# Two cross-attention layers, each followed by a mixture-of-experts feed-forward layer

A Trainium2 kernel in raw Bass, and a series of changes to it. Each change is traced through the code, then its result is given.

The kernel takes four batches of 512 queries through a cross-attention with 16 small heads, an expert layer, a second cross-attention and a second expert layer with shared experts. `phases` runs `first` for every batch and then `step_a` to `step_d`; each step works on a `new` batch and an `old` batch together, in four turns, `i` from 0 to 3. SP and the scalar queue load the inputs and stack the three bf16 parts of keys and queries into `kst` and `qst` by way of DRAM. The tensor engine fills eight PSUM banks, the scalar engine does exponentials and copies, the vector engine does maxima, normalisation and residuals, and the pool engine does some elementwise products. Order between engines comes only from counted semaphores, with `full` giving the count that frees a slot of a ring.

## The inputs

The reference program's inputs, by name, type and shape:

~~~text
x: float32 [4, 512, 128]
ctx_768: float32 [4, 154, 96]
L0_xattn_Wq: float32 [128, 128]
L0_xattn_bq: float32 [128]
L0_xattn_Wk: float32 [96, 128]
L0_xattn_bk: float32 [128]
L0_xattn_Wv: float32 [96, 128]
L0_xattn_bv: float32 [128]
L0_xattn_Wo: float32 [128, 128]
L0_xattn_bo: float32 [128]
L0_ffn_wg: float32 [128, 8]
L0_ffn_W: float32 [8, 128, 128]
L0_ffn_b: float32 [8, 128]
L1_xattn_Wq: float32 [128, 512]
L1_xattn_Wk: float32 [96, 512]
L1_xattn_Wv: float32 [96, 512]
L1_xattn_Wo: float32 [512, 128]
L1_xattn_bo: float32 [128]
L1_ffn_gate_w: float32 [16, 128]
L1_ffn_bias_e: float32 [16]
L1_ffn_up_w: float32 [16, 64, 128]
L1_ffn_down_w: float32 [16, 128, 64]
L1_ffn_shared_up: float32 [256, 128]
L1_ffn_shared_down: float32 [128, 256]
~~~

## The kernel

This version passes the check below. Parts that the changes do not touch are left out, as marked.

~~~python
from contextlib import ExitStack
import concourse.bass as bass
from concourse import mybir
ALU = mybir.AluOpType
ACT = mybir.ActivationFunctionType
AX = mybir.AxisListType.X
F32 = mybir.dt.float32
BF16 = mybir.dt.bfloat16
U32 = mybir.dt.uint32
P = 128
B = 4
NQ = 512
QT = NQ // P
NK = 154
DC = 96
D = 128
H0, HD0 = 16, 8
GH = 4
CH = 5
ROWS = GH * NK
PAIRS0 = H0 // 2
SCALE0 = HD0 ** -0.5
TERMS = [(0, 0), (0, 1), (0, 2), (1, 0), (1, 1), (2, 0)]
KR = len(TERMS) * 2 * HD0
KM = KR + 2
ODD = 52
PW = 3 * P
# ... lines 28 to 31 left out
FIRST = [128 * j // NK for j in range(CH)]
WIDE = [min(128 * j + 127, ROWS - 1) // NK - FIRST[j] + 1 for j in range(CH)]
E0 = 8
CAP = B * NQ // E0
E1 = 16
NG = 4
HT = 10
RT = 8
UPS = [[0, 1, 2], [3, 4, 5], [6, 7], [8, 9]]
PAD = -1.0e30
HIT = 1.0e30
EPS = 1e-5
def build(nc, x, ctx, wk0, bk0, wv0, bv0, wq0, bq0, wo0, bo0, wg, we, be,
          wq1, wk1, wv1, wo1, bo1, gate_w, bias_e, up_w, down_w, sup_w, sdown_w,
          cf, cb, kones, out):
    qd = nc.dram_tensor("q_parts", [3, P, B, NQ], BF16, kind="Internal").ap()
    kd = nc.dram_tensor("k_parts", [3, P, B, NK], BF16, kind="Internal").ap()
    es = ExitStack()
    with es:
        def sb(name, shape, dt=F32):
            return es.enter_context(nc.sbuf_tensor(name, shape, dt))
# ... lines 53 to 113 left out
        s1 = work[:, 0:2 * G1 * CH * P].rearrange("p (t c) -> p t c", t=2)
        pt1 = work[:, 2 * G1 * CH * P:].rearrange("p (t c) -> p t c", t=2)
        rec1 = sb("rec1", [P, G1, GH])
        ao1 = big[:, 14 * NQ:15 * NQ]
        aoT1 = big[:, 15 * NQ:16 * NQ].rearrange("p (c n) -> p c n", n=P)
        qr = work[:, 9 * NQ:10 * NQ]
        nat = work[:, 0:8 * NQ].rearrange("p (t n) -> p t n", n=NQ)
        nat_we = nat[:, 0:2, :].rearrange("p t (e h) -> p (t e) h", h=P)
        nat_up = nat[:, 2:4, :].rearrange("p t (e h) -> p (t e) h", h=P)
        nat_dn = nat[:, 4:6, :].rearrange("p t (e h) -> p (t e) h", h=P)
        nat_sup = nat[:, 6, 0:256].rearrange("p (t h) -> p t h", h=P)
        nat_sdn = nat[:, 6, 256:512].rearrange("p (t h) -> p t h", h=P)
        nat_gw = nat[0:E1, 7, 0:P]
# ... lines 127 to 148 left out
        gm = sb("gm", [P, QT, NG])
        ein = sb("ein", [P, QT, 20])
        cw = sb("cw", [P, QT, E1])
        ps = [es.enter_context(nc.psum_tensor(f"ps{n}", [P, 512], F32)) for n in range(8)]
        s = {n: es.enter_context(nc.semaphore(n)) for n in (
            "ld_ctx ld_x ld_cf ld_cb ld_b ld_w0 ld_w1 ld_nat ld_kones zeros padded ones_row kst_free "
            "ctxT_ps ctxT_in pads k0_ps k0_f k0_hi k0_r k0_mid k0_r2 k0_lo k_wr k_st k_st2 c_pad k1_ps k1_lo k1_hi "
            "ctx4_in v_ps0 v_ps1 v0_in v1_in v_ones wt_ps wt_in "
            "q0_ps q0_f q0_hi q0_r q0_mid q0_r2 q0_lo q_wr q_st "
            "a_mp a_mx a_mT a_negm a_nm_st a_s a_exp a_pv a_rec a_nrm a_at a_ate a_op "
            "b_lg b_c b_sh b_ex b_mask b_pre b_loc b_keep b_kT b_kTb b_kTf b_bc b_mx b_mm b_bias b_yT b_y d_yT d_y "
            "c_q1 c_q1e c_qk c_mx c_sub c_tr c_exp c_pv c_rec c_nrm c_at c_ate c_op "
            "d_lg d_ex d_c d_c3 d_cTp d_cT d_up d_cb d_r d_g d_h d_dn out_wr "
            "xb0 xb2 r0 r1 r2 r3").split()}
        for k in range(4):
            for n in ("ln_st", "ln_ag", "ln_ve", "ln_rs", "ln_xn", "ln_xT", "ln_T"):
                s[f"{n}{k}"] = es.enter_context(nc.semaphore(f"{n}{k}"))
        s["ln_Tf1"] = es.enter_context(nc.semaphore("ln_Tf1"))
        s["ln_Tf3"] = es.enter_context(nc.semaphore("ln_Tf3"))
        def full(b, per, n, ring):
            return b * per + max(n + 1 - ring, 0)
        def phases(eng, first, step_a, step_b, step_c, step_d):
            first(0)
            with eng.Fori(1, B) as b:
                first(b)
            for step in (step_a, step_b, step_c, step_d):
                for i in range(QT):
                    step(0, None, i)
                for i in range(QT):
                    step(1, 0, i)
                with eng.Fori(2, B) as b:
                    for i in range(QT):
                        step(b, b - 1, i)
                for i in range(QT):
                    step(None, B - 1, i)
        RESID = {1: ("r0", 1), 2: ("r1", QT), 3: ("r2", QT)}
        block = es.enter_context(nc.Block())
        @block.sync
        def _(sp):
            sp.dma_start(ctxa, ctx.rearrange("b k c -> k b c")[0:P]).then_inc(s["ld_ctx"], 16)
            sp.dma_start(ctxb, ctx.rearrange("b k c -> k b c")[P:NK]).then_inc(s["ld_ctx"], 16)
            sp.dma_start(cfs[:], cf).then_inc(s["ld_cf"], 16)
            sp.dma_start(xs[:], x.rearrange("b (t p) d -> p (b t) d", p=P)).then_inc(s["ld_x"], 16)
            for dst, src in ((bo0s, bo0), (bo1s, bo1), (biases, bias_e)):
                sp.dma_start(dst[:], src.partition_broadcast(P)).then_inc(s["ld_b"], 16)
            sp.dma_start(wq1s[:], wq1).then_inc(s["ld_w1"], 16)
            sp.dma_start(wk1s, wk1).then_inc(s["ld_w1"], 16)
            sp.dma_start(wv1s, wv1).then_inc(s["ld_w1"], 16)
            sp.dma_start(wo1s[:], wo1.rearrange("(c p) n -> p c n", p=P)).then_inc(s["ld_w1"], 16)
            for n, have in enumerate(("k0_hi", "k0_mid", "k0_lo")):
                sp.wait_ge(s[have], 1)
                sp.dma_start(kd[n], kp[:, n, :].rearrange("p (b k) -> p b k", b=B)).then_inc(s["k_wr"], 16)
            sp.wait_ge(s["zeros"], 1)
            sp.wait_ge(s["k_wr"], 48)
            for t, (_, part) in enumerate(TERMS):
                for a in range(2):
                    for odd in range(2):
                        at = (t * 2 + a) * HD0
                        o = odd * ODD + a * NK
                        src = kd[part].rearrange("(r o a d) b k -> o a d b r k", o=2, a=2, d=HD0)[odd, a]
                        for b in range(B // 2):
                            sp.dma_start(kst[at:at + HD0, b, odd:PAIRS0:2, o:o + NK],
                                         src[:, b]).then_inc(s["k_st"], 16)
            sp.dma_start(kst[KR:KM].rearrange("p b (r o) c -> p (b r) (o c)", o=2),
                         kones.bitcast(BF16).unsqueeze(1).broadcast_to([2, B * PAIRS0 // 2, 2 * PW])).then_inc(s["ld_kones"], 16)
            def first(b):
                for n, have in enumerate(("q0_hi", "q0_mid", "q0_lo")):
                    sp.wait_ge(s[have], b + 1)
                    sp.dma_start(qd[n][:, b, :], qp[:, n, :]).then_inc(s["q_wr"], 16)
                sp.wait_ge(s["q_wr"], 48 * b + 48)
                for t, (part, _) in enumerate(TERMS):
                    sp.dma_start(qst[16 * t:16 * t + 16, b, :, :],
                                 qd[part].rearrange("(r q) b n -> q b r n", q=16)[:, b]).then_inc(s["q_st"], 16)
            def step_a(new, old, i):
                if new is not None and i == QT - 1:
                    sp.wait_ge(s["a_negm"], new + 1)
                    for a in range(2):
                        sp.dma_start(qst[KR + a:KR + a + 1, new, :, :],
                                     negm[a:H0:2, :]).then_inc(s["a_nm_st"], 16)
            def nothing(new, old, i):
                pass
            def step_d(new, old, i):
                if old is not None and i == QT - 1:
                    sp.wait_ge(s["r3"], old + 1)
                    sp.dma_start(out.rearrange("(b t p) d -> b p t d", b=B, p=P)[old],
                                 xs[:].rearrange("p (b t) d -> p b t d", b=B)[:, old]).then_inc(s["out_wr"], 16)
# ... lines 235 to 237 left out
        def _(pool):
            nc.gpsimd.memset(keys[0:KM, :].bitcast(U32), 0).then_inc(s["zeros"], 1)
            nc.gpsimd.memset(k1[:], 0.0).then_inc(s["padded"], 1)
            pool.wait_ge(s["ld_cf"], 16)
            def ln(k, b):
                pool.wait_ge(s[f"ln_ve{k}"], b + 1)
                nc.gpsimd.tensor_tensor(rstd[:, b, :], ve[:, b, :], minus_half, ALU.pow).then_inc(s[f"ln_rs{k}"], 1)
            def add_bias(k, b, bias, done):
                pool.wait_ge(s[f"ln_xn{k}"], QT * b + QT)
                xb = xs[:].rearrange("p (b t) d -> p b t d", b=B)[:, b]
                nc.gpsimd.tensor_tensor(xb, xb, bias[:].unsqueeze(1).broadcast_to([P, QT, D]), ALU.add)\
                    .then_inc(s[done], 1)
            pool.wait_ge(s["ld_b"], 48)
            def first(b):
                ln(0, b)
                pool.wait_ge(s["q0_hi"], b + 1)
                nc.gpsimd.tensor_tensor(qr, qf, qp[:, 0, :], ALU.subtract).then_inc(s["q0_r"], 1)
                pool.wait_ge(s["q0_mid"], b + 1)
                pool.wait_ge(s["q_wr"], 48 * b)
                nc.gpsimd.tensor_tensor(qp[:, 2, :], qr, qp[:, 1, :], ALU.subtract).then_inc(s["q0_lo"], 1)
                add_bias(0, b, bo0s, "xb0")
            def step_a(new, old, i):
                pass
            def step_b(new, old, i):
                if new is not None and i == 0:
                    ln(1, new)
            def step_c(new, old, i):
                if new is not None and i == 0:
                    ln(2, new)
                    add_bias(2, new, bo1s, "xb2")
            def step_d(new, old, i):
                if old is not None:
                    for j in ([0] if i == 0 else []) + ([i + 1] if i + 1 < QT else []):
                        for t in UPS[j]:
                            pool.wait_ge(s["d_r"], HT * old + t + 1)
                            pool.wait_ge(s["d_dn"], HT * old)
                            if t < RT:
                                pool.wait_ge(s["d_g"], RT * old + t + 1)
                            nc.gpsimd.tensor_tensor(hh[:, t, :], gg[:, t % 4, :] if t < RT else rr[:, t % 5, :],
                                                    rr[:, t % 5, :], ALU.mult).then_inc(s["d_h"], 1)
                if new is not None and i == 0:
                    ln(3, new)
            phases(pool, first, step_a, step_b, step_c, step_d)
        @block.scalar
        def _(act):
            for dst, src in ((wk0s[0:DC], wk0), (wk0s[DC:DC + 1], bk0.unsqueeze(0)), (wq0s[:], wq0),
                             (bq0s[:], bq0.unsqueeze(1)), (wv0s[0:DC], wv0), (wv0s[DC:DC + 1], bv0.unsqueeze(0)),
                             (wo0s[:], wo0)):
                act.dma_start(dst, src).then_inc(s["ld_w0"], 16)
            act.dma_start(cbs[:], cb.bitcast(BF16)).then_inc(s["ld_cb"], 16)
            for dst, src in ((wgs[:], wg), (bes[:], be), (nat_we, we.rearrange("e f h -> f e h")),
                             (nat_up, up_w.rearrange("(t u) i h -> (u i) t h", u=2)),
# ... lines 290 to 292 left out
                             (nat_sdn, sdown_w.rearrange("d (t i) -> d t i", i=P)), (nat_gw, gate_w)):
                act.dma_start(dst, src).then_inc(s["ld_nat"], 16)
            for n in range(2):
                act.wait_ge(s["ctxT_ps"], n + 1)
                nc.scalar.activation(ctxT[0:DC, n * 2 * NK:(n + 1) * 2 * NK], ps[2 + n][0:DC, 0:2 * NK], ACT.Copy)\
                    .then_inc(s["ctxT_in"], 1)
            act.wait_ge(s["k0_f"], 2)
            nc.scalar.activation(kp[:, 0, :], kf, ACT.Copy).then_inc(s["k0_hi"], 1)
            act.wait_ge(s["k0_r"], 1)
            nc.scalar.activation(kp[:, 1, :], kr, ACT.Copy).then_inc(s["k0_mid"], 1)
            act.wait_ge(s["padded"], 1)
            for n in range(2 * PAIRS1):
                p, h = n // 2, n % 2
                act.wait_ge(s["k1_ps"], n + 1)
                nc.scalar.activation(k1[0:64, 2 * h:2 * h + 2, p, 0, :],
                                     ps[4 + n % 4][0:64, 0:2 * NK].rearrange("p (b k) -> p b k", b=2),
                                     ACT.Copy).then_inc(s["k1_lo"], 1)
            weights = [(weT[:, 0:4, :], 4), (weT[:, 4:8, :], 4), (upT[:, 0:4, :], 4), (upT[:, 4:8, :], 4),
                       (upT[:, 8:10, :], 2), (dnT[:, 0:4, :], 4), (dnT[:, 4:8, :], 4), (dnT[:, 8:10, :], 2)]
            for n, (dst, c) in enumerate(weights):
                act.wait_ge(s["wt_ps"], n + 1)
                nc.scalar.activation(dst, ps[2 + n % 2][:, 0:c * P].rearrange("p (t n) -> p t n", n=P), ACT.Copy)\
                    .then_inc(s["wt_in"], 1)
            act.wait_ge(s["wt_ps"], 9)
            nc.scalar.activation(gateT[:], ps[2][:, 0:E1], ACT.Copy).then_inc(s["wt_in"], 1)
            act.wait_ge(s["zeros"], 1)
            act.wait_ge(s["k_wr"], 48)
            for t, (_, part) in enumerate(TERMS):
                for a in range(2):
                    for odd in range(2):
                        at = (t * 2 + a) * HD0
                        o = odd * ODD + a * NK
                        src = kd[part].rearrange("(r o a d) b k -> o a d b r k", o=2, a=2, d=HD0)[odd, a]
                        for b in range(B // 2, B):
                            act.dma_start(kst[at:at + HD0, b, odd:PAIRS0:2, o:o + NK],
                                          src[:, b]).then_inc(s["k_st2"], 16)
            def lnT_out(k, b):
                act.wait_ge(s[f"ln_xT{k}"], b + 1)
                if k == 0:
                    act.wait_ge(s["q0_ps"], b)
                    nc.scalar.activation(lnTf[:], ps[0][:], ACT.Copy).then_inc(s["ln_T0"], 1)
                    return
                nc.scalar.activation(lnT[:, b, :], ps[0][:], ACT.Copy).then_inc(s[f"ln_T{k}"], 1)
                if k != 2:
                    act.wait_ge(s["b_lg" if k == 1 else "d_lg"], b)
                    nc.scalar.activation(lnTf[:], ps[0][:], ACT.Copy).then_inc(s[f"ln_Tf{k}"], 1)
            def first(b):
                lnT_out(0, b)
                act.wait_ge(s["q0_f"], b + 1)
                act.wait_ge(s["q_wr"], 48 * b)
                nc.scalar.activation(qp[:, 0, :], qf, ACT.Copy).then_inc(s["q0_hi"], 1)
                act.wait_ge(s["q0_r"], b + 1)
                nc.scalar.activation(qp[:, 1, :], qr, ACT.Copy).then_inc(s["q0_mid"], 1)
                act.wait_ge(s["v_ps1"], b + 1)
                for j in range(CH):
                    bank, at = ((6, 0), (6, 256), (7, 0), (7, 256), (6, 128))[j]
                    v = ps[bank][:, at:at + G1 * WIDE[j] * HD1].rearrange("p (g w d) -> p g w d", g=G1, w=WIDE[j])
                    for w in range(WIDE[j]):
                        nc.scalar.activation(v1[:, b, j, :, w, 0:HD1], v[:, :, w, :], ACT.Copy,
                                             scale=winmask[:, j, w:w + 1]).then_inc(s["v1_in"], 1)
            def step_a(new, old, i):
                if old is not None:
                    for n in range(CH * i, CH * i + CH):
                        act.wait_ge(s["a_s"], CH * 4 * old + n + 1)
                        act.wait_ge(s["a_pv"], full(old, CH * 4, n, 4))
                        nc.scalar.activation(pt0[:, n % 4, :], ps[4 + n % 2][:], ACT.Exp, scale=SCALE0)\
                            .then_inc(s["a_exp"], 1)
                    if i == QT - 1:
                        act.wait_ge(s["a_at"], old + 1)
                        nc.scalar.activation(aoT0[:], ps[1][:], ACT.Copy).then_inc(s["a_ate"], 1)
                if new is not None and i == QT - 1:
                    act.wait_ge(s["a_mT"], new + 1)
                    act.wait_ge(s["a_nm_st"], 32 * new)
                    nc.scalar.activation(negm[:], ps[0][0:H0, :], ACT.Copy, scale=-1.0).then_inc(s["a_negm"], 1)
            def step_b(new, old, i):
                if old is not None and i == QT - 1:
                    act.wait_ge(s["b_mm"], E0 * old + E0)
                    act.wait_ge(s["b_y"], old)
                    nc.scalar.activation(yT, ps[6][:], ACT.Copy).then_inc(s["b_yT"], 1)
                if new is None:
                    return
# ... lines 374 to 378 left out
                if i == 3:
                    act.wait_ge(s["b_kT"], new + 1)
                    kt = ps[0][0:E0, 0:256].bitcast(BF16)
                    nc.scalar.activation(cT[:, new, :], ps[0][:, 0:256].bitcast(BF16), ACT.Copy).then_inc(s["b_kTb"], 1)
                    act.wait_ge(s["b_bias"], new)
                    nc.scalar.activation(kTf[:], kt, ACT.Copy).then_inc(s["b_kTf"], 1)
            def step_c(new, old, i):
                def q1_out(b, i):
                    act.wait_ge(s["c_q1"], QT * b + i + 1)
                    act.wait_ge(s["c_qk"], 16 * b + 4 * i)
                    nc.scalar.activation(q1T.rearrange("p r n -> p (r n)"), ps[0][:], ACT.Copy).then_inc(s["c_q1e"], 1)
                def exps(b, i):
                    for u in range(3):
                        n = 3 * i + u
                        c = 512 if u < 2 else 256
                        act.wait_ge(s["c_tr"], 12 * b + n + 1)
                        act.wait_ge(s["c_pv"], full(b, 2 * QT, 2 * i + 1, 4))
                        nc.scalar.activation(pt1[:, i % 2, 512 * u:512 * u + c], ps[4 + n % 2][:, 0:c], ACT.Exp,
                                             scale=SCALE1).then_inc(s["c_exp"], 1)
                if old is not None:
# ... lines 399 to 404 left out
                    act.wait_ge(s["c_at"], QT * old + i + 1)
                    nc.scalar.activation(aoT1.rearrange("p c n -> p (c n)"), ps[1][:], ACT.Copy).then_inc(s["c_ate"], 1)
                    if i < QT - 2:
                        q1_out(old, i + 2)
                if new is not None and i == 0:
                    lnT_out(2, new)
            def step_d(new, old, i):
                if old is not None:
                    for j in ([0] if i == 0 else []) + ([i + 1] if i + 1 < QT else []):
                        for t in UPS[j]:
                            act.wait_ge(s["d_up"], HT * old + t + 1)
                            act.wait_ge(s["d_h"], full(old, HT, t, 5))
                            nc.scalar.activation(rr[:, t % 5, :], ps[2 + t % 2][:], ACT.Relu).then_inc(s["d_r"], 1)
                if old is not None and i == QT - 1:
                    act.wait_ge(s["d_dn"], HT * old + HT)
                    act.wait_ge(s["d_y"], old)
                    nc.scalar.activation(yT, ps[6][:], ACT.Copy).then_inc(s["d_yT"], 1)
                if new is not None:
                    if i == 0:
                        lnT_out(3, new)
                    if i == 1:
                        act.wait_ge(s["d_lg"], new + 1)
                        nc.scalar.activation(lex[:].rearrange("p t e -> p (t e)"), ps[0][:, 0:QT * E1], ACT.Exp,
                                             scale=-1.0).then_inc(s["d_ex"], 1)
                    if i == 3:
                        act.wait_ge(s["d_cTp"], new + 1)
                        nc.scalar.activation(cT[:, new, :], ps[0][:, 0:256].bitcast(BF16), ACT.Copy)\
                            .then_inc(s["d_cT"], 1)
            phases(act, first, step_a, step_b, step_c, step_d)
        @block.tensor
        def _(pe):
# ... lines 436 to 438 left out
            for b in range(B):
# ... lines 440 to 442 left out
                if b % 2:
                    last.then_inc(s["ctxT_ps"], 1)
            pe.wait_ge(s["ctxT_in"], 2)
            pe.wait_ge(s["ones_row"], 1)
            pe.wait_ge(s["ld_w0"], 112)
            for n in range(2):
                mm(ps[4 + n][:, 0:2 * NK], wk0s, ctxT[:, n * 2 * NK:(n + 1) * 2 * NK], start=True, stop=True)\
                    .then_inc(s["k0_ps"], 1)
            pe.wait_ge(s["ld_w1"], 64)
            pe.wait_ge(s["k0_f"], 2)
            for n in range(2 * PAIRS1):
                p, h = n // 2, n % 2
                if n >= 4:
                    pe.wait_ge(s["k1_lo"], n - 3)
                    pe.wait_ge(s["k1_hi"], n - 3)
                mm(ps[4 + n % 4][:, 0:2 * NK], wk1s[:, p * P:(p + 1) * P],
                   ctxT[0:DC, h * 2 * NK:(h + 1) * 2 * NK], start=True, stop=True).then_inc(s["k1_ps"], 1)
            pe.wait_ge(s["ld_nat"], 128)
            blocks_of = ([[nat_we[:, 4 * n + e, :] for e in range(4)] for n in range(2)]
# ... lines 462 to 471 left out
            pe.wait_ge(s["wt_in"], 7)
            nc.tensor.transpose(ps[2][:, 0:E1], nat_gw, ident[0:E1, 0:E1]).then_inc(s["wt_ps"], 1)
            pe.wait_ge(s["k1_lo"], 8)
            pe.wait_ge(s["k1_hi"], 8)
            pe.wait_ge(s["ld_cb"], 16)
            def ln(k, b):
                for i in range(QT):
                    pe.wait_ge(s[f"ln_xn{k}"], QT * b + i + 1)
                    last = nc.tensor.transpose(ps[0][:, i * P:(i + 1) * P], xn[:, i, :], ident)
                last.then_inc(s[f"ln_xT{k}"], 1)
            def first(b):
                pe.wait_ge(s["ln_T0"], b)
                ln(0, b)
                pe.wait_ge(s["ln_T0"], b + 1)
                pe.wait_ge(s["q0_f"], b)
                mm(ps[1][:], wq0s[:], lnTf[:], start=True, stop=True).then_inc(s["q0_ps"], 1)
                pe.wait_ge(s["ctx4_in"], b + 1)
                pe.wait_ge(s["v0_in"], CH * b)
                for j in range(CH):
                    last = mm(ps[4 + j // 4][:, j % 4 * P:j % 4 * P + P], ctx4[:, j * P:(j + 1) * P], wv0s,
                              start=True, stop=True)
                last.then_inc(s["v_ps0"], 1)
                pe.wait_ge(s["v1_in"], 8 * b)
                for j in (0, 4, 1, 2, 3):
                    bank, at = ((6, 0), (6, 256), (7, 0), (7, 256), (6, 128))[j]
                    n = WIDE[j] * HD1
                    rhs = wv1s.rearrange("p (g c) -> p g c", g=G1)[:, :, FIRST[j] * HD1:FIRST[j] * HD1 + n]
                    last = mm(ps[bank][:, at:at + G1 * n].rearrange("p (g c) -> p g c", g=G1),
                              ctx4[0:DC, j * P:(j + 1) * P], rhs, start=True, stop=True)
                last.then_inc(s["v_ps1"], 1)
            PARTS = [[(0, 0)], [(0, P)], [(0, 2 * P), (1, 0)], [(1, P)], [(1, 2 * P)]]
            def step_a(new, old, i):
                def maxima(p):
                    n = PAIRS0 * i + p
                    o = p % 2 * ODD
                    pe.wait_ge(s["a_mx"], full(new, PAIRS0 * QT, n, 2))
                    mm(ps[2 + p % 2][:, 0:2 * NK], qst[0:KR, new, p, i * P:(i + 1) * P],
                       kst[0:KR, new, p, o:o + 2 * NK], start=True, stop=True).then_inc(s["a_mp"], 1)
                def scores(j):
                    n = CH * i + j
                    pe.wait_ge(s["a_exp"], full(old, CH * 4, n, 2))
                    for q, (e, c) in enumerate(PARTS[j]):
                        last = mm(ps[4 + n % 2][:], kst[:, old, 2 * i + e, c:c + P], qst[:, old, 2 * i + e, :],
                                  start=(q == 0), stop=(q == len(PARTS[j]) - 1))
                    last.then_inc(s["a_s"], 1)
                def values(j):
                    n = CH * i + j
                    pe.wait_ge(s["a_exp"], CH * 4 * old + n + 1)
                    if j == 0:
                        pe.wait_ge(s["a_nrm"], full(old, 4, i, 2))
                    for q in range(QT):
                        last = mm(ps[6 + i % 2][:, 36 * q:36 * q + 36], pt0[:, n % 4, q * P:(q + 1) * P],
                                  v0[:, old, j, i].rearrange("p a d -> p (a d)"),
                                  start=(j == 0 and q == 0), stop=(j == CH - 1), skip_group_check=True)
                    last.then_inc(s["a_pv"], 1)
                if new is not None and i == 0:
                    pe.wait_ge(s["q_st"], 96 * new + 96)
                    if old is None:
                        pe.wait_ge(s["k_st"], 16 * 24 * B // 2)
                        pe.wait_ge(s["k_st2"], 16 * 24 * B // 2)
                        pe.wait_ge(s["wt_in"], 9)
                        pe.wait_ge(s["ln_T0"], B)
                        pe.wait_ge(s["q0_f"], B)
                        pe.wait_ge(s["v0_in"], CH * B)
                        pe.wait_ge(s["v1_in"], 8 * B)
                if old is not None and i == 0:
# ... lines 538 to 546 left out
                        for p in order[j]:
                            maxima(p)
                    if old is not None:
                        values(j)
                        if j + 2 < CH:
                            scores(j + 2)
                if i == QT - 1:
                    if old is not None:
                        pe.wait_ge(s["a_nrm"], 4 * old + 4)
                        pe.wait_ge(s["r0"], old)
                        for q in range(QT):
                            last = nc.tensor.transpose(ps[1][:, q * P:(q + 1) * P], ao0[:, q, :], ident)
                        last.then_inc(s["a_at"], 1)
                    if new is not None:
                        pe.wait_ge(s["a_mx"], PAIRS0 * QT * (new + 1))
                        pe.wait_ge(s["a_negm"], new)
                        for q in range(QT):
                            last = nc.tensor.transpose(ps[0][0:H0, q * P:(q + 1) * P], mx[:, q, :], ident)
                        last.then_inc(s["a_mT"], 1)
                    if old is not None:
# ... lines 567 to 570 left out
                        last.then_inc(s["a_op"], 1)
            def step_b(new, old, i):
                def spread(e):
                    pe.wait_ge(s["b_mx"], full(old, E0, e, 2))
                    mm(ps[4 + e % 2][:], sel8[:, e, :], cT[:, old, :], start=True, stop=True).then_inc(s["b_bc"], 1)
                if old is not None:
                    if i == 0:
# ... lines 578 to 581 left out
                        pe.wait_ge(s["b_yT"], old)
                        mm(ps[6][:], bes[:], kTf[:], start=True, stop=False).then_inc(s["b_bias"], 1)
                    if i < QT - 1:
                        spread(2 * i + 2)
# ... lines 586 to 596 left out
                if new is not None:
                    if i == 0:
                        if old is None:
                            pe.wait_ge(s["r0"], B)
                            pe.wait_ge(s["a_negm"], B)
                        pe.wait_ge(s["b_kTf"], new)
# ... lines 603 to 631 left out
                def scores(b, i):
                    pe.wait_ge(s["c_q1e"], QT * b + i + 1)
                    for p in range(PAIRS1):
                        n = PAIRS1 * i + p
                        pe.wait_ge(s["c_sub"], full(b, 16, n, 2))
                        mm(ps[2 + p % 2][:, 0:2 * NK], q1T[:, p, :], k1[:, b, p].rearrange("p a k -> p (a k)"),
                           start=True, stop=True).then_inc(s["c_qk"], 1)
# ... lines 639 to 647 left out
                def values(b, i):
                    for g in range(G1):
                        pe.wait_ge(s["c_nrm"], full(b, 2 * QT, 2 * i + g, 2))
                        for j in range(CH):
                            c = CH * g + j
                            pe.wait_ge(s["c_exp"], 12 * b + 3 * i + c // 4 + 1)
                            f, w = FIRST[j], WIDE[j]
                            last = mm(ps[6 + g][:, f * 65:(f + w) * 65], pt1[:, i % 2, c * P:(c + 1) * P],
                                      v1[:, b, j, g, 0:w, :].rearrange("p w d -> p (w d)"),
                                      start=(j == 0), stop=(j == CH - 1), skip_group_check=True)
                        last.then_inc(s["c_pv"], 1)
# ... lines 659 to 689 left out
            def step_d(new, old, i):
                def up(t):
                    pe.wait_ge(s["d_r"], full(old, HT, t, 2))
                    mm(ps[2 + t % 2][:], upT[:, t, :], lnT[:, old, :], start=True, stop=True).then_inc(s["d_up"], 1)
                    if t < RT:
                        pe.wait_ge(s["d_g"], full(old, RT, t, 2))
                        mm(ps[4 + t % 2][:], sel48[:, t, :], cT[:, old, :], start=True, stop=True).then_inc(s["d_cb"], 1)
                if old is not None:
                    if i == 0:
                        pe.wait_ge(s["d_cT"], old + 1)
                        for t in UPS[0]:
                            up(t)
                        pe.wait_ge(s["d_yT"], old)
                    if i < QT - 1:
                        for t in UPS[i + 1]:
                            up(t)
                    for t in UPS[i]:
                        pe.wait_ge(s["d_h"], HT * old + t + 1)
                        mm(ps[6][:], dnT[:, t, :], hh[:, t, :], start=(t == 0), stop=(t == HT - 1))\
                            .then_inc(s["d_dn"], 1)
                    if i == QT - 1:
                        pe.wait_ge(s["d_yT"], old + 1)
                        pe.wait_ge(s["r3"], old)
                        for q in range(QT):
                            last = nc.tensor.transpose(ps[7][:, q * P:(q + 1) * P], yT[:, q * P:(q + 1) * P], ident)
                        last.then_inc(s["d_y"], 1)
                if new is not None:
                    if i == 0:
                        if old is None:
                            pe.wait_ge(s["r2"], QT * B)
                        pe.wait_ge(s["d_cT"], new)
                        ln(3, new)
                    if i == 1:
                        pe.wait_ge(s["ln_Tf3"], new + 1)
                        for q in range(QT):
                            last = mm(ps[0][:, q * E1:(q + 1) * E1], lnTf[:, q * P:(q + 1) * P], gateT[:],
                                      start=True, stop=True)
                        last.then_inc(s["d_lg"], 1)
                    if i == 3:
                        pe.wait_ge(s["d_c3"], new + 1)
                        for q in range(QT):
                            last = nc.tensor.transpose(ps[0][:, 64 * q:64 * q + 64].bitcast(BF16), part[:, q, :], identb)
                        last.then_inc(s["d_cTp"], 1)
            phases(pe, first, step_a, step_b, step_c, step_d)
        @block.vector
        def _(dve):
# ... lines 736 to 738 left out
                def __init__(self, name, base, per):
                    self.sem, self.base, self.per, self.n = s[name], base * per, per, 0
                def __call__(self, ins):
                    self.n += 1
                    ins.then_inc(self.sem, 1)
                    dve.wait_ge(self.sem, self.base + self.n)
                def add(self, ins):
                    self.n += 1
                    ins.then_inc(self.sem, 1)
                def wait(self):
                    dve.wait_ge(self.sem, self.base + self.n)
                def hold(self):
                    self.add(v.memset(tick[:, 1:2], 0.0))
# ... lines 752 to 776 left out
            dve.wait_ge(s["ld_x"], 16)
            dve.wait_ge(s["ctxT_in"], 2)
            dve.wait_ge(s["ones_row"], 1)
            dve.wait_ge(s["ld_w0"], 112)
            dve.wait_ge(s["ld_b"], 48)
            dve.wait_ge(s["pads"], 1)
            def ln(k, b):
                xb = xs[:].rearrange("p (b t) d -> p b t d", b=B)[:, b]
                if k:
                    name, per = RESID[k]
                    dve.wait_ge(s[name], per * b + per)
                dve.wait_ge(s[f"ln_xn{k}"], QT * b)
                if k and isinstance(b, int) and b == 0:
                    dve.wait_ge(s[f"ln_xn{k - 1}"], QT * B)
                    dve.wait_ge(s[f"ln_xT{k - 1}"], B)
                for i in range(QT):
                    v.bn_stats(st[:, i, :], xb[:, i, :]).then_inc(s[f"ln_st{k}"], 1)
                dve.wait_ge(s[f"ln_st{k}"], QT * b + QT)
                v.memset(tick[:, 0:1], 0.0).then_inc(s[f"ln_ag{k}"], 1)
                for i in range(QT):
                    v.bn_aggr(mv[:, i, :], st[:, i, :]).then_inc(s[f"ln_ag{k}"], 1)
                dve.wait_ge(s[f"ln_ag{k}"], (QT + 1) * b + QT + 1)
                ts(ve[:, b, :], mv[:, :, 1], EPS, None, ALU.add).then_inc(s[f"ln_ve{k}"], 1)
                dve.wait_ge(s[f"ln_rs{k}"], b + 1)
                dve.wait_ge(s[f"ln_xT{k}"], b)
                for i in range(QT):
                    ts(xn[:, i, :], xb[:, i, :], mv[:, i, 0:1], rstd[:, b, i:i + 1], ALU.subtract, ALU.mult)\
                        .then_inc(s[f"ln_xn{k}"], 1)
            def first(b):
                ln(0, b)
                dve.wait_ge(s["v_ps1"], b)
                v.tensor_copy(ctx4[:, 0:ROWS].rearrange("p (a k) -> p a k", a=GH),
                              ctxT[:].rearrange("p (b k) -> p b k", b=B)[:, b].unsqueeze(1)
                              .broadcast_to([DC + 1, GH, NK])).then_inc(s["ctx4_in"], 1)
                dve.wait_ge(s["q0_ps"], b + 1)
                dve.wait_ge(s["q0_r"], b)
                dve.wait_ge(s["q0_hi"], b)
                ts(qf, ps[1][:], bq0s[:], None, ALU.add).then_inc(s["q0_f"], 1)
                dve.wait_ge(s["v_ps0"], b + 1)
                for j in range(CH):
                    src = ps[4 + j // 4][:, j % 4 * P:j % 4 * P + P]
                    tt(v0[:, b, j, :, :, 0:HD0], src.rearrange("p (g a d) -> p g a d", g=4, a=GH),
                       headmask[:, j, :].unsqueeze(1).unsqueeze(3).broadcast_to([P, 4, GH, HD0]), ALU.mult)\
                        .then_inc(s["v0_in"], 1)
            def step_a(new, old, i):
                if new is not None:
                    for p in range(PAIRS0):
                        dve.wait_ge(s["a_mp"], PAIRS0 * QT * new + PAIRS0 * i + p + 1)
                        if p == 0 and i == 0:
                            dve.wait_ge(s["a_mT"], new)
                        v.reduce_max(mx[:, i, 2 * p:2 * p + 2],
                                     ps[2 + p % 2][:, 0:2 * NK].rearrange("p (a k) -> p a k", a=2), AX)\
                            .then_inc(s["a_mx"], 1)
                if old is not None:
                    dve.wait_ge(s["a_pv"], 4 * CH * old + CH * i + CH)
                    o = ps[6 + i % 2][:, 0:QT * 36].rearrange("p (q a d) -> p q a d", q=QT, a=GH)
                    dve.wait_ge(s["a_nrm"], 4 * old + i)
                    v.reciprocal(rec0[:], o[:, :, :, HD0]).then_inc(s["a_rec"], 1)
                    dve.wait_ge(s["a_rec"], 4 * old + i + 1)
                    dve.wait_ge(s["a_at"], old)
                    tt(ao0[:].rearrange("p q (g a d) -> p q g a d", g=4, a=GH)[:, :, i], o[:, :, :, 0:HD0],
                       rec0[:].unsqueeze(3).broadcast_to([P, QT, GH, HD0]), ALU.mult).then_inc(s["a_nrm"], 1)
                    if i == QT - 1:
                        dve.wait_ge(s["a_op"], old + 1)
                        dve.wait_ge(s["xb0"], old + 1)
                        xb = xs[:].rearrange("p (b t) d -> p b (t d)", b=B)[:, old]
                        tt(xb, ps[1][:], xb, ALU.add).then_inc(s["r0"], 1)
            def step_b(new, old, i):
                if old is not None:
                    for j in ([0] if i == 0 else []) + ([i + 1] if i + 1 < QT else []):
                        for e in (2 * j, 2 * j + 1):
                            dve.wait_ge(s["b_bc"], E0 * old + e + 1)
                            dve.wait_ge(s["b_mm"], full(old, E0, e, 4))
                            tt(mxr[:, e % 4, :], ps[4 + e % 2][:], lnT[:, old, :], ALU.mult).then_inc(s["b_mx"], 1)
                    if i == QT - 1:
                        dve.wait_ge(s["b_y"], old + 1)
                        xb = xs[:].rearrange("p (b t) d -> p b t d", b=B)[:, old]
                        for q in range(QT):
                            stt(xb[:, q, :], ps[7][:, q * P:(q + 1) * P], gate[:, old, q:q + 1], xb[:, q, :],
                                ALU.mult, ALU.add).then_inc(s["r1"], 1)
                if new is None:
                    return
# ... lines 859 to 927 left out
            def step_d(new, old, i):
                if old is not None:
                    for j in ([0] if i == 0 else []) + ([i + 1] if i + 1 < QT else []):
                        for t in UPS[j]:
                            if t < RT:
                                dve.wait_ge(s["d_r"], HT * old + t + 1)
                                dve.wait_ge(s["d_cb"], RT * old + t + 1)
                                dve.wait_ge(s["d_h"], HT * old + max(t - 3, 0))
                                tt(gg[:, t % 4, :], ps[4 + t % 2][:], rr[:, t % 5, :], ALU.mult).then_inc(s["d_g"], 1)
                    if i == QT - 1:
                        dve.wait_ge(s["d_y"], old + 1)
# ... lines 939 to 985 left out
                    c(v.tensor_copy(c3[:, :, 1, :], lsh[:]))
                    tt(c3[:, :, 2, :], lsh[:], c3[:, :, 1, :], ALU.subtract).then_inc(s["d_c3"], 1)
                    assert c.n == c.per
            phases(dve, first, step_a, step_b, step_c, step_d)
def _consts():
    import numpy as np
    cf = np.zeros((P, P + 34), np.float32)
    cf[:, 0:P] = np.eye(P)
    for j in range(CH):
        for p in range(P):
            r = P * j + p
            if r < ROWS:
                cf[p, P + j * GH + r // NK] = 1
                cf[p, P + 20 + 2 * j + r // NK - FIRST[j]] = 1
    cf[:, P + 30:] = -0.5
    cb = np.zeros((P, 19 * P), np.float32)
    cb[:, 0:P] = np.eye(P)
    cb[:, P:2 * P] = np.triu(np.ones((P, P)), 1)
    cb[:, 2 * P:3 * P] = 1
    for e in range(E0):
        cb[e, (3 + e) * P:(4 + e) * P] = 1
    for t in range(RT):
        for part in range(3):
            for c in range(P):
                cb[part * E1 + 2 * t + c // 64, (11 + t) * P + c] = 1
    ko = np.zeros((2, 2, PW), np.float32)
    for a in range(2):
        for odd in range(2):
            ko[a, odd, odd * ODD + a * NK:odd * ODD + (a + 1) * NK] = 1
    one = 0x3F80
    return cf, (cb * one).astype(np.uint16), (ko * one).reshape(2, 2 * PW).astype(np.uint16)
_INS = ["x", "ctx_768", "L0_xattn_Wk", "L0_xattn_bk", "L0_xattn_Wv", "L0_xattn_bv", "L0_xattn_Wq", "L0_xattn_bq",
        "L0_xattn_Wo", "L0_xattn_bo", "L0_ffn_wg", "L0_ffn_W", "L0_ffn_b", "L1_xattn_Wq", "L1_xattn_Wk",
        "L1_xattn_Wv", "L1_xattn_Wo", "L1_xattn_bo", "L1_ffn_gate_w", "L1_ffn_bias_e", "L1_ffn_up_w",
        "L1_ffn_down_w", "L1_ffn_shared_up", "L1_ffn_shared_down"]
def kernel(**inputs):
    import numpy as _np
# ... lines 1023 to 1027 left out
    for name in _INS:
        a = _np.ascontiguousarray(inputs[name])
        arrays[f"in_{name}"] = a
        args.append(nc.dram_tensor(f"in_{name}", a.shape, _mybir.dt.from_np(a.dtype), kind="ExternalInput").ap())
    for name, a in zip(("const_f", "const_b", "const_k"), _consts()):
        arrays[name] = a
        args.append(nc.dram_tensor(name, a.shape, _mybir.dt.from_np(a.dtype), kind="ExternalInput").ap())
    args.append(nc.dram_tensor("out", (B * NQ, D), F32, kind="ExternalOutput").ap())
# ... lines 1036 to 1039 left out
~~~

## The check

Each version is built for the chip and then run in the instruction-level simulator with its race detector on. The run must end, and the outputs must be finite and agree with the reference within bounds. A version can fail by a data race (a PSUM bank conflict among them), a semaphore race, a deadlock, NaN or inf, wrong values, a read of memory that it has not written, or a refusal by the build. The simulator fills memory that was never written with NaN and refuses most reads of bytes that still belong to an earlier tile.

## Change 1, to the kernel above

~~~diff
--- before.py
+++ after.py
@@ -152,7 +152,7 @@
         ps = [es.enter_context(nc.psum_tensor(f"ps{n}", [P, 512], F32)) for n in range(8)]
         s = {n: es.enter_context(nc.semaphore(n)) for n in (
             "ld_ctx ld_x ld_cf ld_cb ld_b ld_w0 ld_w1 ld_nat ld_kones zeros padded ones_row kst_free "
-            "ctxT_ps ctxT_in pads k0_ps k0_f k0_hi k0_r k0_mid k0_r2 k0_lo k_wr k_st k_st2 c_pad k1_ps k1_lo k1_hi "
+            "ctxT_ps ctxT_in pads k0_ps k0_f k0_hi k0_r k0_mid k0_r2 k0_lo k_wr k_st0 k_st1 k_st2 c_pad k1_ps k1_lo k1_hi "
             "ctx4_in v_ps0 v_ps1 v0_in v1_in v_ones wt_ps wt_in "
             "q0_ps q0_f q0_hi q0_r q0_mid q0_r2 q0_lo q_wr q_st "
             "a_mp a_mx a_mT a_negm a_nm_st a_s a_exp a_pv a_rec a_nrm a_at a_ate a_op "
@@ -200,15 +200,16 @@
                 sp.dma_start(kd[n], kp[:, n, :].rearrange("p (b k) -> p b k", b=B)).then_inc(s["k_wr"], 16)
             sp.wait_ge(s["zeros"], 1)
             sp.wait_ge(s["k_wr"], 48)
-            for t, (_, part) in enumerate(TERMS):
-                for a in range(2):
-                    for odd in range(2):
-                        at = (t * 2 + a) * HD0
-                        o = odd * ODD + a * NK
-                        src = kd[part].rearrange("(r o a d) b k -> o a d b r k", o=2, a=2, d=HD0)[odd, a]
-                        for b in range(B // 2):
+            def stack_keys(b):
+                for t, (_, part) in enumerate(TERMS):
+                    for a in range(2):
+                        for odd in range(2):
+                            at = (t * 2 + a) * HD0
+                            o = odd * ODD + a * NK
+                            src = kd[part].rearrange("(r o a d) b k -> o a d b r k", o=2, a=2, d=HD0)[odd, a]
                             sp.dma_start(kst[at:at + HD0, b, odd:PAIRS0:2, o:o + NK],
-                                         src[:, b]).then_inc(s["k_st"], 16)
+                                         src[:, b]).then_inc(s[f"k_st{min(b, 2)}"], 16)
+            stack_keys(0)
             sp.dma_start(kst[KR:KM].rearrange("p b (r o) c -> p (b r) (o c)", o=2),
                          kones.bitcast(BF16).unsqueeze(1).broadcast_to([2, B * PAIRS0 // 2, 2 * PW])).then_inc(s["ld_kones"], 16)
             def first(b):
@@ -220,6 +221,9 @@
                     sp.dma_start(qst[16 * t:16 * t + 16, b, :, :],
                                  qd[part].rearrange("(r q) b n -> q b r n", q=16)[:, b]).then_inc(s["q_st"], 16)
             def step_a(new, old, i):
+                if old is None and i == 0:
+                    for b in range(1, B):
+                        stack_keys(b)
                 if new is not None and i == QT - 1:
                     sp.wait_ge(s["a_negm"], new + 1)
                     for a in range(2):
@@ -526,9 +530,11 @@
                     last.then_inc(s["a_pv"], 1)
                 if new is not None and i == 0:
                     pe.wait_ge(s["q_st"], 96 * new + 96)
+                    if isinstance(new, int):
+                        pe.wait_ge(s[f"k_st{new}"], 16 * 24)
+                    else:
+                        pe.wait_ge(s["k_st2"], 16 * 24 * (B - 2))
                     if old is None:
-                        pe.wait_ge(s["k_st"], 16 * 24 * B // 2)
-                        pe.wait_ge(s["k_st2"], 16 * 24 * B // 2)
                         pe.wait_ge(s["wt_in"], 9)
                         pe.wait_ge(s["ln_T0"], B)
                         pe.wait_ge(s["q0_f"], B)
~~~

The SP queue now issues the kst stacking DMAs for every batch through stack_keys, counted on k_st0, k_st1 and k_st2, and the tensor engine waits per batch, while the scalar queue's loop is unchanged. Two things are to be checked: whether each region of kst for batches 2 and 3 is written by one queue only, and whether k_st2 at 16 * 24 * (B - 2) means every DMA counted on it has landed.

The scalar queue keeps `for b in range(B // 2, B)`, which copies into `kst[at:at + HD0, b, odd:PAIRS0:2, o:o + NK]`: 6 × 2 × 2 = 24 copies for each of batches 2 and 3. SP's `step_a` calls `stack_keys(b)` for 1, 2 and 3, with the same `at`, `o` and destination. SP's earlier waits are on the key parts, `zeros`, `k_wr`, the query parts and `q_wr`. A wait on `q0_hi` shows only that the scalar queue issued its copies; their landing is counted on `k_st2`, which SP never awaits. The Trainium skill's DMA page lets only a waited completion semaphore order two DMAs. Two queues therefore write the same bytes unordered.

`k_st2` now receives 96 × 16 = 1536, while the tensor engine waits for 768. Increments of either queue can fill that count, a second fault, and the one that could release reads early, since the duplicate copies carry equal bytes. It is met later: that wait comes after batches 0 and 1, whereas SP's first batch-2 copy needs no wait after batch 1's copies.

Verdict: it fails with a data race.

Result: the version failed with a data race.

~~~text
RaceCondition: Single-core race (core 0)
WRITE(keys) without proper synchronization with prior op WRITE(keys) that updates k_st2 to 16, but this WRITE only waited on k_st2 >= 0. Both are SDMA packets (numbered per (queue, engine) ring, over the whole run, in the order their producers registered them): prior is packets on HWDGE queue of Activation (qActDynamicHW) engines 0,1,2,3,4,5,6,7 (#16 on engine 0); current is packets on HWDGE queue of SP (qSPDynamicHW) engines 0,1,2,3,4,5,6,7 (#99 on engine 0): different DMA queues, and nothing but a waited semaphore orders packets across queues. Remedy: wait the earlier DMA's semaphore before  [cut]
[cut]
~~~

## Change 2, to the kernel above

~~~diff
--- before.py
+++ after.py
@@ -152,7 +152,7 @@
         ps = [es.enter_context(nc.psum_tensor(f"ps{n}", [P, 512], F32)) for n in range(8)]
         s = {n: es.enter_context(nc.semaphore(n)) for n in (
             "ld_ctx ld_x ld_cf ld_cb ld_b ld_w0 ld_w1 ld_nat ld_kones zeros padded ones_row kst_free "
-            "ctxT_ps ctxT_in pads k0_ps k0_f k0_hi k0_r k0_mid k0_r2 k0_lo k_wr k_st k_st2 c_pad k1_ps k1_lo k1_hi "
+            "ctxT_ps ctxT_in pads k0_ps k0_f k0_hi k0_r k0_mid k0_r2 k0_lo k_wr k_st0 k_st1 k_st2 c_pad k1_ps k1_lo k1_hi "
             "ctx4_in v_ps0 v_ps1 v0_in v1_in v_ones wt_ps wt_in "
             "q0_ps q0_f q0_hi q0_r q0_mid q0_r2 q0_lo q_wr q_st "
             "a_mp a_mx a_mT a_negm a_nm_st a_s a_exp a_pv a_rec a_nrm a_at a_ate a_op "
@@ -200,15 +200,16 @@
                 sp.dma_start(kd[n], kp[:, n, :].rearrange("p (b k) -> p b k", b=B)).then_inc(s["k_wr"], 16)
             sp.wait_ge(s["zeros"], 1)
             sp.wait_ge(s["k_wr"], 48)
-            for t, (_, part) in enumerate(TERMS):
-                for a in range(2):
-                    for odd in range(2):
-                        at = (t * 2 + a) * HD0
-                        o = odd * ODD + a * NK
-                        src = kd[part].rearrange("(r o a d) b k -> o a d b r k", o=2, a=2, d=HD0)[odd, a]
-                        for b in range(B // 2):
+            def stack_keys(b):
+                for t, (_, part) in enumerate(TERMS):
+                    for a in range(2):
+                        for odd in range(2):
+                            at = (t * 2 + a) * HD0
+                            o = odd * ODD + a * NK
+                            src = kd[part].rearrange("(r o a d) b k -> o a d b r k", o=2, a=2, d=HD0)[odd, a]
                             sp.dma_start(kst[at:at + HD0, b, odd:PAIRS0:2, o:o + NK],
-                                         src[:, b]).then_inc(s["k_st"], 16)
+                                         src[:, b]).then_inc(s[f"k_st{min(b, 2)}"], 16)
+            stack_keys(0)
             sp.dma_start(kst[KR:KM].rearrange("p b (r o) c -> p (b r) (o c)", o=2),
                          kones.bitcast(BF16).unsqueeze(1).broadcast_to([2, B * PAIRS0 // 2, 2 * PW])).then_inc(s["ld_kones"], 16)
             def first(b):
@@ -220,6 +221,9 @@
                     sp.dma_start(qst[16 * t:16 * t + 16, b, :, :],
                                  qd[part].rearrange("(r q) b n -> q b r n", q=16)[:, b]).then_inc(s["q_st"], 16)
             def step_a(new, old, i):
+                if old is None and i == 0:
+                    for b in range(1, B):
+                        stack_keys(b)
                 if new is not None and i == QT - 1:
                     sp.wait_ge(s["a_negm"], new + 1)
                     for a in range(2):
@@ -315,17 +319,6 @@
                     .then_inc(s["wt_in"], 1)
             act.wait_ge(s["wt_ps"], 9)
             nc.scalar.activation(gateT[:], ps[2][:, 0:E1], ACT.Copy).then_inc(s["wt_in"], 1)
-            act.wait_ge(s["zeros"], 1)
-            act.wait_ge(s["k_wr"], 48)
-            for t, (_, part) in enumerate(TERMS):
-                for a in range(2):
-                    for odd in range(2):
-                        at = (t * 2 + a) * HD0
-                        o = odd * ODD + a * NK
-                        src = kd[part].rearrange("(r o a d) b k -> o a d b r k", o=2, a=2, d=HD0)[odd, a]
-                        for b in range(B // 2, B):
-                            act.dma_start(kst[at:at + HD0, b, odd:PAIRS0:2, o:o + NK],
-                                          src[:, b]).then_inc(s["k_st2"], 16)
             def lnT_out(k, b):
                 act.wait_ge(s[f"ln_xT{k}"], b + 1)
                 if k == 0:
@@ -526,9 +519,11 @@
                     last.then_inc(s["a_pv"], 1)
                 if new is not None and i == 0:
                     pe.wait_ge(s["q_st"], 96 * new + 96)
+                    if isinstance(new, int):
+                        pe.wait_ge(s[f"k_st{new}"], 16 * 24)
+                    else:
+                        pe.wait_ge(s["k_st2"], 16 * 24 * (B - 2))
                     if old is None:
-                        pe.wait_ge(s["k_st"], 16 * 24 * B // 2)
-                        pe.wait_ge(s["k_st2"], 16 * 24 * B // 2)
                         pe.wait_ge(s["wt_in"], 9)
                         pe.wait_ge(s["ln_T0"], B)
                         pe.wait_ge(s["q0_f"], B)
~~~

All kst stacking DMAs move to the SP queue through stack_keys, with k_st0, k_st1 and k_st2 awaited per batch, and the scalar queue's loop and its waits go. Two things are to be checked: whether each wait on k_st0, k_st1 or k_st2 covers every DMA into the batch of kst read next, and whether later scalar writes such as qp stay ordered without the removed waits on zeros and k_wr.

`stack_keys(b)` issues 6 × 2 × 2 = 24 copies of 16: 384 on `k_st0`, 384 on `k_st1`, and 768 on `k_st2` from batches 2 and 3 together. `old` is None only in `step(0, None, i)`, so batches 1 to 3 are stacked once, at `i == 0`, ahead of SP's wait on `a_negm`. The tensor engine asks for `16 * 24` when `new` is 0 or 1 and for `16 * 24 * (B - 2)` = 768 inside the `Fori`. Each threshold is its semaphore's whole total, so every copy has landed, and an `old` batch was awaited one step before as `new`.

The removed waits stood before copies that read `kd` and overwrote cleared rows; those copies now follow SP's own waits on `zeros` and `k_wr`. For `qp`, the scalar engine writes part 0 after `act.wait_ge(s["q_wr"], 48 * b)`, three landed copies per earlier batch, the third issued after `q0_lo` and so after the pool's reads. Part 1 follows `q0_r` at b + 1. Neither order used a removed wait.

Verdict: it passes the check.

Result: the version passed the check.

## Change 3, on top of change 2

~~~diff
--- before.py
+++ after.py
@@ -152,7 +152,7 @@
         ps = [es.enter_context(nc.psum_tensor(f"ps{n}", [P, 512], F32)) for n in range(8)]
         s = {n: es.enter_context(nc.semaphore(n)) for n in (
             "ld_ctx ld_x ld_cf ld_cb ld_b ld_w0 ld_w1 ld_nat ld_kones zeros padded ones_row kst_free "
-            "ctxT_ps ctxT_in pads k0_ps k0_f k0_hi k0_r k0_mid k0_r2 k0_lo k_wr k_st0 k_st1 k_st2 c_pad k1_ps k1_lo k1_hi "
+            "ctxT_ps ctxT_in pads k0_ps k0_f k0_hi k0_r k0_mid k0_r2 k0_lo k_wr k_st c_pad k1_ps k1_lo k1_hi "
             "ctx4_in v_ps0 v_ps1 v0_in v1_in v_ones wt_ps wt_in "
             "q0_ps q0_f q0_hi q0_r q0_mid q0_r2 q0_lo q_wr q_st "
             "a_mp a_mx a_mT a_negm a_nm_st a_s a_exp a_pv a_rec a_nrm a_at a_ate a_op "
@@ -208,7 +208,7 @@
                             o = odd * ODD + a * NK
                             src = kd[part].rearrange("(r o a d) b k -> o a d b r k", o=2, a=2, d=HD0)[odd, a]
                             sp.dma_start(kst[at:at + HD0, b, odd:PAIRS0:2, o:o + NK],
-                                         src[:, b]).then_inc(s[f"k_st{min(b, 2)}"], 16)
+                                         src[:, b]).then_inc(s["k_st"], 16)
             stack_keys(0)
             sp.dma_start(kst[KR:KM].rearrange("p b (r o) c -> p (b r) (o c)", o=2),
                          kones.bitcast(BF16).unsqueeze(1).broadcast_to([2, B * PAIRS0 // 2, 2 * PW])).then_inc(s["ld_kones"], 16)
@@ -519,10 +519,7 @@
                     last.then_inc(s["a_pv"], 1)
                 if new is not None and i == 0:
                     pe.wait_ge(s["q_st"], 96 * new + 96)
-                    if isinstance(new, int):
-                        pe.wait_ge(s[f"k_st{new}"], 16 * 24)
-                    else:
-                        pe.wait_ge(s["k_st2"], 16 * 24 * (B - 2))
+                    pe.wait_ge(s["k_st"], 16 * 24 * (new + 1))
                     if old is None:
                         pe.wait_ge(s["wt_in"], 9)
                         pe.wait_ge(s["ln_T0"], B)
~~~

The three semaphores k_st0, k_st1 and k_st2 become one k_st, and the tensor engine waits for 16 * 24 * (new + 1) before each batch. Two things are to be checked: whether the total of k_st increments issued by stack_keys matches the last threshold awaited, and whether k_st can reach each threshold only when all 24 DMAs into kst for batch new have landed.

`stack_keys` runs for four batches with 24 copies of 16 each, which makes 4 × 384 = 1536. The last wait, with `new` at 3, asks for 16 * 24 * 4 = 1536. The totals agree, and that one threshold does need every copy.

The wait for batch 0 asks for 384. SP issues batch 0's 24 copies, then the ones rows and the query copies, then batches 1 to 3 in `step_a`. Its waits between are on the query parts and `q_wr`; none is on `k_st`, so no wait on that semaphore separates batch 1's increments from batch 0's.

Each copy's slowest dimension is `HD0` = 8 on both sides. By the Trainium skill's DMA page such a copy uses 8 engines, and the issuing sequencer posts the other 8 counts at once. So the 48 copies of batches 1 and 2, which SP issues with no wait between them, can give 48 × 8 = 384 before any of their data has landed. Nor does SP wait for the tensor engine to pass `pe.wait_ge(s["k_st"], 16 * 24 * (new + 1))`, so batch 1's counts are unordered with the wait for 384, which then does not stand for one set of copies: a semaphore race.

Verdict: it fails with a semaphore race.

Result: the version failed with a semaphore race.

~~~text
SemaphoreRace: SP (I-183) increments semaphore 124:k_st from 384 to 400 and is not ordered after PE (I-1652)'s wait for it >= 384, which can be met by SP (I-71) (incremented it to 16), SP (I-72) (incremented it to 32), SP (I-73) (incremented it to 48), SP (I-74) (incremented it to 64), SP (I-75) (incremented it to 80), SP (I-76) (incremented it to 96), SP (I-77) (incremented it to 112), SP (I-78) (incremented it to 128), SP (I-79) (incremented it to 144), SP (I-80) (incremented it to 160), SP (I-81) (incremented it to 176), SP (I-82) (incremented it to 192), SP (I-83) (incremented it to 208), SP (I-84) (incremented it to 224), SP (I-85) (incremented it to 240), SP (I-86) (incremented it to 256), SP (I-87) (incremented it to 272), SP (I-88) (incremented it to 288), SP (I-89) (incremented it to 304), SP (I-90) (incremented it to 320), SP (I-91) (incremented it to 336), SP (I-92) (incremented it to 352), SP (I-93) (incremented it to 368), SP (I-94) (incremented it to 384) and also by SP (I-72) (incremented it to 32), SP (I-73) (incremented it to 48), SP (I-74) (incremented it to 64), SP (I-75) (incremented it to 80), SP (I-76) (incremented it to 96), SP (I-77) (incremented it to 112), SP (I-78) (incremented it to 128), SP (I-79) (incremented it to 144), SP (I-80) (incremented it to  [cut]
~~~

## Change 4, on top of change 2

This one passes the check and is taken as given; later changes start from it.

~~~diff
--- before.py
+++ after.py
@@ -117,6 +117,7 @@
         ao1 = big[:, 14 * NQ:15 * NQ]
         aoT1 = big[:, 15 * NQ:16 * NQ].rearrange("p (c n) -> p c n", n=P)
         qr = work[:, 9 * NQ:10 * NQ]
+        oT = work[0:36, 0:NQ]
         nat = work[:, 0:8 * NQ].rearrange("p (t n) -> p t n", n=NQ)
         nat_we = nat[:, 0:2, :].rearrange("p t (e h) -> p (t e) h", h=P)
         nat_up = nat[:, 2:4, :].rearrange("p t (e h) -> p (t e) h", h=P)
@@ -152,7 +153,7 @@
         ps = [es.enter_context(nc.psum_tensor(f"ps{n}", [P, 512], F32)) for n in range(8)]
         s = {n: es.enter_context(nc.semaphore(n)) for n in (
             "ld_ctx ld_x ld_cf ld_cb ld_b ld_w0 ld_w1 ld_nat ld_kones zeros padded ones_row kst_free "
-            "ctxT_ps ctxT_in pads k0_ps k0_f k0_hi k0_r k0_mid k0_r2 k0_lo k_wr k_st0 k_st1 k_st2 c_pad k1_ps k1_lo k1_hi "
+            "ctxT_ps ctxT_in pads k0_ps k0_f k0_hi k0_r k0_mid k0_r2 k0_lo k_wr k_st0 k_st1 k_st2 k_st3 a_oT a_oN c_pad k1_ps k1_lo k1_hi "
             "ctx4_in v_ps0 v_ps1 v0_in v1_in v_ones wt_ps wt_in "
             "q0_ps q0_f q0_hi q0_r q0_mid q0_r2 q0_lo q_wr q_st "
             "a_mp a_mx a_mT a_negm a_nm_st a_s a_exp a_pv a_rec a_nrm a_at a_ate a_op "
@@ -171,7 +172,10 @@
             first(0)
             with eng.Fori(1, B) as b:
                 first(b)
-            for step in (step_a, step_b, step_c, step_d):
+            for new, old in ((0, None), (1, 0), (2, 1), (3, 2), (None, 3)):
+                for i in range(QT):
+                    step_a(new, old, i)
+            for step in (step_b, step_c, step_d):
                 for i in range(QT):
                     step(0, None, i)
                 for i in range(QT):
@@ -208,7 +212,7 @@
                             o = odd * ODD + a * NK
                             src = kd[part].rearrange("(r o a d) b k -> o a d b r k", o=2, a=2, d=HD0)[odd, a]
                             sp.dma_start(kst[at:at + HD0, b, odd:PAIRS0:2, o:o + NK],
-                                         src[:, b]).then_inc(s[f"k_st{min(b, 2)}"], 16)
+                                         src[:, b]).then_inc(s[f"k_st{b}"], 16)
             stack_keys(0)
             sp.dma_start(kst[KR:KM].rearrange("p b (r o) c -> p (b r) (o c)", o=2),
                          kones.bitcast(BF16).unsqueeze(1).broadcast_to([2, B * PAIRS0 // 2, 2 * PW])).then_inc(s["ld_kones"], 16)
@@ -350,6 +354,9 @@
                         act.wait_ge(s["a_pv"], full(old, CH * 4, n, 4))
                         nc.scalar.activation(pt0[:, n % 4, :], ps[4 + n % 2][:], ACT.Exp, scale=SCALE0)\
                             .then_inc(s["a_exp"], 1)
+                    act.wait_ge(s["a_pv"], CH * (4 * old + i + 1))
+                    act.wait_ge(s["a_oN"], 4 * old + i)
+                    nc.scalar.activation(oT, ps[6 + i % 2][0:36, :], ACT.Copy).then_inc(s["a_oT"], 1)
                     if i == QT - 1:
                         act.wait_ge(s["a_at"], old + 1)
                         nc.scalar.activation(aoT0[:], ps[1][:], ACT.Copy).then_inc(s["a_ate"], 1)
@@ -511,18 +518,12 @@
                     n = CH * i + j
                     pe.wait_ge(s["a_exp"], CH * 4 * old + n + 1)
                     if j == 0:
-                        pe.wait_ge(s["a_nrm"], full(old, 4, i, 2))
-                    for q in range(QT):
-                        last = mm(ps[6 + i % 2][:, 36 * q:36 * q + 36], pt0[:, n % 4, q * P:(q + 1) * P],
-                                  v0[:, old, j, i].rearrange("p a d -> p (a d)"),
-                                  start=(j == 0 and q == 0), stop=(j == CH - 1), skip_group_check=True)
-                    last.then_inc(s["a_pv"], 1)
+                        pe.wait_ge(s["a_oT"], full(old, 4, i, 2))
+                    mm(ps[6 + i % 2][0:36, :], v0[:, old, j, i].rearrange("p a d -> p (a d)"), pt0[:, n % 4, :],
+                       start=(j == 0), stop=(j == CH - 1)).then_inc(s["a_pv"], 1)
                 if new is not None and i == 0:
                     pe.wait_ge(s["q_st"], 96 * new + 96)
-                    if isinstance(new, int):
-                        pe.wait_ge(s[f"k_st{new}"], 16 * 24)
-                    else:
-                        pe.wait_ge(s["k_st2"], 16 * 24 * (B - 2))
+                    pe.wait_ge(s[f"k_st{new}"], 16 * 24)
                     if old is None:
                         pe.wait_ge(s["wt_in"], 9)
                         pe.wait_ge(s["ln_T0"], B)
@@ -545,6 +546,14 @@
                         values(j)
                         if j + 2 < CH:
                             scores(j + 2)
+                if old is not None:
+                    pe.wait_ge(s["a_oT"], 4 * old + i + 1)
+                    pe.wait_ge(s["a_nrm"], 4 * old + i)
+                    pe.wait_ge(s["r0"], old)
+                    for q in range(QT):
+                        last = nc.tensor.transpose(ps[1][:, 36 * q:36 * q + 36], oT[:, q * P:(q + 1) * P],
+                                                   ident[0:36, 0:36])
+                    last.then_inc(s["a_oN"], 1)
                 if i == QT - 1:
                     if old is not None:
                         pe.wait_ge(s["a_nrm"], 4 * old + 4)
@@ -823,8 +832,8 @@
                                      ps[2 + p % 2][:, 0:2 * NK].rearrange("p (a k) -> p a k", a=2), AX)\
                             .then_inc(s["a_mx"], 1)
                 if old is not None:
-                    dve.wait_ge(s["a_pv"], 4 * CH * old + CH * i + CH)
-                    o = ps[6 + i % 2][:, 0:QT * 36].rearrange("p (q a d) -> p q a d", q=QT, a=GH)
+                    dve.wait_ge(s["a_oN"], 4 * old + i + 1)
+                    o = ps[1][:, 0:QT * 36].rearrange("p (q a d) -> p q a d", q=QT, a=GH)
                     dve.wait_ge(s["a_nrm"], 4 * old + i)
                     v.reciprocal(rec0[:], o[:, :, :, HD0]).then_inc(s["a_rec"], 1)
                     dve.wait_ge(s["a_rec"], 4 * old + i + 1)
~~~

## Change 5, on top of change 4

~~~diff
--- before.py
+++ after.py
@@ -276,13 +276,12 @@
             def step_d(new, old, i):
                 if old is not None:
                     for j in ([0] if i == 0 else []) + ([i + 1] if i + 1 < QT else []):
-                        for t in UPS[j]:
+                        for t in [t for t in UPS[j] if t < RT]:
                             pool.wait_ge(s["d_r"], HT * old + t + 1)
                             pool.wait_ge(s["d_dn"], HT * old)
-                            if t < RT:
-                                pool.wait_ge(s["d_g"], RT * old + t + 1)
-                            nc.gpsimd.tensor_tensor(hh[:, t, :], gg[:, t % 4, :] if t < RT else rr[:, t % 5, :],
-                                                    rr[:, t % 5, :], ALU.mult).then_inc(s["d_h"], 1)
+                            pool.wait_ge(s["d_g"], RT * old + t + 1)
+                            nc.gpsimd.tensor_tensor(hh[:, t, :], gg[:, t % 4, :], rr[:, t % 5, :], ALU.mult)\
+                                .then_inc(s["d_h"], 1)
                 if new is not None and i == 0:
                     ln(3, new)
             phases(pool, first, step_a, step_b, step_c, step_d)
@@ -415,6 +414,11 @@
                             act.wait_ge(s["d_up"], HT * old + t + 1)
                             act.wait_ge(s["d_h"], full(old, HT, t, 5))
                             nc.scalar.activation(rr[:, t % 5, :], ps[2 + t % 2][:], ACT.Relu).then_inc(s["d_r"], 1)
+                        for t in [t for t in UPS[j] if t >= RT]:
+                            act.wait_ge(s["d_r"], HT * old + t + 1)
+                            act.wait_ge(s["d_dn"], HT * old)
+                            act.wait_ge(s["d_h"], HT * old + t)
+                            nc.scalar.activation(hh[:, t, :], rr[:, t % 5, :], ACT.Square).then_inc(s["d_h"], 1)
                 if old is not None and i == QT - 1:
                     act.wait_ge(s["d_dn"], HT * old + HT)
                     act.wait_ge(s["d_y"], old)
~~~

The squares for hh blocks with t >= RT move from the pool engine to a scalar-engine Square activation, and both engines now increment d_h. Two things are to be checked: whether each value of d_h awaited still implies that the named hh and rr blocks are finished, given increments from two engines, and whether the scalar engine's new wait for HT * old + t on d_h can always be met.

Per batch the pool adds 8 to `d_h`, for t from 0 to 7, and the scalar engine adds 2, which is `HT` = 10. The square for t = 8 waits for `HT * old + 8`, all of the pool's eight; the one for t = 9 waits for the first square's own increment. The pool starts the next batch only with `d_dn` at ten per earlier batch, after the tensor engine's last down matmul, which itself needed `d_h` at `HT * old + 10`. Increments thus arrive in block order, and each value still names finished blocks. The next batch's `Relu` into `rr` waits for at least ten per earlier batch, so slots 3 and 4 are no longer being read.

The squares come at `i` = 2, after all ten `Relu` copies. The pool's block 7 needs `d_r` and `d_g` at 8; the vector product behind `d_g` needs `d_h` at 4. The tensor engine's `up(9)` stands behind down matmuls that ask for `d_h` up to 6. None of these needs a square, so the wait for 8 is always met.

Verdict: it passes the check.

Result: the version passed the check.
